# A change to a kernel

A Trainium2 kernel in raw Bass. Each change is traced through the code before it is run; then its result is given, and at the end why.

## The inputs

From the reference program:

~~~python
kernel_name = 'mk_seq_postln_d2_jaxref_r8_af3cf1'
~~~

The reference program's inputs, by name, type and shape:

~~~text
L0_attn_hidden_states: float32 [2, 1024, 128]
L0_attn_in_proj_w: float32 [512, 128]
L0_attn_conv_w: float32 [256, 4]
L0_attn_conv_b: float32 [256]
L0_attn_out_proj_w: float32 [128, 256]
L0_attn_log_dt: float32 [256]
L0_attn_A_re: float32 [256, 16]
L0_attn_A_im: float32 [256, 16]
L0_attn_C_re: float32 [256, 16]
L0_attn_C_im: float32 [256, 16]
L0_attn_D_skip: float32 [256]
L0_ffn_router_w: float32 [128, 64]
L0_ffn_router_b: float32 [64]
L0_ffn_w1: float32 [64, 128, 32]
L0_ffn_b1: float32 [64, 32]
L0_ffn_w2: float32 [64, 32, 128]
L0_ffn_b2: float32 [64, 128]
L0_ffn_sw1: float32 [2, 128, 256]
L0_ffn_sb1: float32 [2, 256]
L0_ffn_sw2: float32 [2, 256, 128]
L0_ffn_sb2: float32 [2, 128]
L1_attn_norm1_w: float32 [128]
L1_attn_norm2_w: float32 [128]
L1_attn_g_wq: float32 [128, 128]
L1_attn_g_kv_down: float32 [128, 32]
L1_attn_g_k_up: float32 [32, 32]
L1_attn_g_v_up: float32 [32, 32]
L1_attn_g_wo: float32 [128, 128]
L1_attn_l_wq: float32 [128, 128]
L1_attn_l_wk: float32 [128, 32]
L1_attn_l_wv: float32 [128, 32]
L1_attn_l_wo: float32 [128, 128]
L1_ffn_Wr: float32 [128, 8]
L1_ffn_br: float32 [8]
L1_ffn_W1: float32 [8, 128, 512]
L1_ffn_W2: float32 [8, 512, 128]
~~~

## The kernel

This version passes the check below. Parts that the changes do not touch are left out, as marked.

~~~python
import numpy as np
from contextlib import ExitStack
import concourse.bass as bass
from concourse import mybir
B, L, DM = 2, 1024, 128
T = B * L
CH = 512
NCH = T // CH
DIN, NST = 256, 16
MH = DIN // 128
Q = 32
NJ = L // Q
GC = 8
NG = MH * 32 // GC
# ... lines 15 to 18 left out
H, KVH, HD, LAT, WIN = 16, 4, 8, 32, 32
QL = 128 - WIN
NL = -(-L // QL)
LP = WIN + NL * QL
# ... lines 23 to 25 left out
EPS_LN, EPS_RMS = 1e-5, 1e-6
MAGIC = 12582912.0
TWO_PI = 6.283185
# ... lines 29 to 32 left out
K_Q31, K_MRE, K_MIM, K_LROW, K_JROW, K_SEL = 0, 1, 2, 3, 36, 68
K_MEAN, K_HEAD, K_DEN, K_ID, K_CAUS, K_BAND, K_N = 72, 200, 328, 456, 584, 712, 808
def constants():
# ... lines 36 to 66 left out
    first = np.tile(np.arange(E2, 0, -1, dtype=np.float32), (128, NT))
    kept = rope[:, :, :32].reshape(2, 2, 32, 2, CH)
    kept = np.concatenate([kept[:, :, :, n % 2] for n in range(NCH)], 2)
    rope = np.concatenate([rope, kept], 3).transpose(0, 2, 1, 3)
    return {"consts": c, "rope": rope, "sel1": sel1.reshape(128, -1),
            "sel2": sel2.reshape(2 * E2, -1), "first": first}
def lay_out(x):
# ... lines 74 to 83 stand in the diff
    for n in names:
        v = x[n].reshape(MH, 4, 32, NST).transpose(1, 3, 0, 2)
        by_state.append(np.broadcast_to(v[:, None], (4, 2, NST, MH, 32)).reshape(128, 64))
# ... lines 87 to 97 stand in the diff
                                 x["L0_ffn_sw1"].transpose(1, 0, 2).reshape(DM, -1)], 1)
    a["m1_b1"] = np.concatenate([x["L0_ffn_b1"].reshape(KB1, 128), x["L0_ffn_sb1"].reshape(KBS, 128)]).T
    w2 = np.concatenate([x["L0_ffn_w2"].reshape(KB1, 128, DM), x["L0_ffn_sw2"].reshape(KBS, 128, DM)])
    a["m1_w2"] = w2.transpose(1, 0, 2).reshape(128, -1)
    a["m1_b2"] = np.concatenate([x["L0_ffn_b2"], x["L0_ffn_sb2"]])
    swap = np.arange(128) ^ 1
# ... lines 104 to 120 left out
def spread(ap, axis, n):
    dims = [list(d) for d in ap.ap]
    return bass.AP(tensor=ap.tensor, offset=ap.offset, ap=dims[:axis] + [[0, n]] + dims[axis:])
def build(nc, dram, out, stages=99):
    f32, f32r, bf16, i32 = (mybir.dt.float32, mybir.dt.float32r, mybir.dt.bfloat16, mybir.dt.int32)
    ALU, ACT, AX = mybir.AluOpType, mybir.ActivationFunctionType, mybir.AxisListType
    ADD, SUB, MUL = ALU.add, ALU.subtract, ALU.mult
    stack = ExitStack()
    def sem(name):
        return stack.enter_context(nc.semaphore(name))
    def sb(name, shape, dt=f32):
        return stack.enter_context(nc.sbuf_tensor(name, shape, dt))
    with stack:
        cst = sb("cst", [128, K_N])
        X = sb("X", [128, T])
        xn = sb("xn", [128, B, LP])
        work = sb("work", [128, 4 * T + 256])
        dev, sq, y0 = (work[:, n * T:(n + 1) * T] for n in range(3))
        wts = {name: sb("w_" + name, list(dram[name].shape)) for name in dram
               if name.split("_")[0] in ("r1", "m1", "norm", "g", "l", "r2", "sel2", "first")
# ... lines 141 to 148 stand in the diff
        def place(at, *shape, dt=f32):
            n = int(np.prod(shape))
            words = n // (2 if dt == bf16 else 1)
            assert at + words <= AREA, (at, shape)
            v = arena[:, at:at + words]
            if dt != f32:
                v = v.bitcast(dt)
            names = "abcd"[:len(shape)]
            return v.rearrange(f"p ({' '.join(names)}) -> p {' '.join(names)}",
                               **{k: s for k, s in zip(names, shape)})
# ... lines 159 to 170 left out
        def halve(eng, high, low, value, done):
            link(eng, eng.tensor_copy(high, value))
            eng.tensor_tensor(low, value, high.bitcast(f32), SUB).then_inc(done, 1)
# ... lines 174 to 178 left out
        def const(at, n, rows=128):
            return cst[0:rows, at:at + n]
        chain = {}
        def link(eng, ins):
            s = chain[eng.engine]
            s[1] += 1
            ins.then_inc(s[0], 1)
            eng.wait_ge(s[0], s[1])
        for e, n in ((nc.vector, "vector_step"), (nc.scalar, "scalar_step"), (nc.gpsimd, "pool_step")):
            chain[e.engine] = [sem(n), 0]
        consts_in, first_in, par_in, wout_in = sem("consts_in"), sem("first_in"), sem("par_in"), sem("wout_in")
        m1_in, attn_in, m2_in = sem("m1_in"), sem("attn_in"), sem("m2_in")
        resid_ready = sem("resid_ready")
# ... lines 192 to 197 left out
        def tok(c):
            return slice(c * CH, (c + 1) * CH)
        def xn_tok(c):
            return xn[:, c // 2, WIN + c % 2 * CH:WIN + (c % 2 + 1) * CH]
        def pe_norm(pe, k, rms):
            if not rms:
                for c in range(NCH):
                    pe.wait_ge(resid_ready, NCH * resid_index[k] + c + 1)
# ... lines 206 to 211 left out
        def act_norm(act, k, rms):
            for c in range(NCH):
                if rms:
                    if k == 2:
                        act.wait_ge(normed, NCH * k - NCH + c + 1)
                    else:
                        act.wait_ge(resid_ready, NCH * resid_index[k] + c + 1)
# ... lines 219 to 223 left out
            for c in range(NCH):
                act.wait_ge(var_ready, NCH * k + c + 1)
                link(act, act.activation(y0[:, tok(c)], bank[4 + c][:, :], ACT.Ln,
                                         bias=eps[:, rms:rms + 1]))
                act.activation(y0[:, tok(c)], y0[:, tok(c)], ACT.Exp, scale=-0.5).then_inc(guess_ready, 1)
# ... lines 229 to 232 left out
        def dve_norm(dve, k, rms):
            if not rms:
                for c in range(NCH):
                    dve.wait_ge(mean_ready, ln_index[k] * NCH + c + 1)
                    dve.tensor_tensor(dev[:, tok(c)], X[:, tok(c)], bank[c][:, :], SUB).then_inc(dev_ready, 1)
            for c in range(NCH):
                dve.wait_ge(guess_ready, NCH * k + c + 1)
                y = y0[:, tok(c)]
                rsqrt_step(dve, y, bank[4 + c][:, :], sq[:, tok(c)], EPS_RMS if rms else EPS_LN)
                if rms:
                    dve.scalar_tensor_tensor(xn_tok(c), X[:, tok(c)], wts["norm_w"][:, k - 2:k - 1], y, MUL, MUL)\
                        .then_inc(normed, 1)
                else:
# ... lines 246 to 319 stand in the diff
                pe.wait_ge(xq_ready, m + 1)
                if k >= 2:
                    pe.wait_ge(uv_used, k - 1)
                for w, b0 in ((EU, 0), (EV, 2)):
                    for c in range(GC):
                        for g in range(4):
                            r = slice(32 * g, 32 * g + 32)
                            ins = pe.matmul(bank[b0 + k % 2][r, 64 * c:64 * c + 64], w[r, 32 * m + c0 + c, :],
                                            xq[r, m, :, c0 + c], start=True, stop=True)
                ins.then_inc(uv_ready, 1)
            def to_outputs(k):
                m, c0 = k // 4, GC * (k % 4)
# ... lines 332 to 338 stand in the diff
                    mc = 32 * m + c0 + c
                    for g in range(4):
                        r = slice(32 * g, 32 * g + 32)
                        o = bank[4 + k % 2][r, 64 * c:64 * c + 64]
                        pe.matmul(o, TP[r, mc, :], xq[r, m, :, c0 + c], start=True, stop=False)
# ... lines 344 to 351 stand in the diff
                if k + 1 < NG:
                    to_states(k + 1)
                to_outputs(k)
            for c in range(NCH):
                pe.wait_ge(gated, NCH * (MH - 1) + c + 1)
                if c == 0:
                    pe.wait_ge(wout_in, 16)
                    pe.wait_ge(y_copied, NG)
                for m in range(MH):
# ... lines 361 to 382 stand in the diff
            k, r, p = tmp
            link(dve, dve.tensor_scalar(x, x, -150.0, 88.0, ALU.max, ALU.min))
            link(dve, dve.tensor_scalar(k, x, LOG2E, MAGIC, MUL, ADD))
            link(dve, dve.tensor_scalar(k, k, MAGIC, None, SUB))
            link(dve, dve.scalar_tensor_tensor(r, k, -LN2H, x, MUL, ADD))
            link(dve, dve.scalar_tensor_tensor(r, k, -LN2L, r, MUL, ADD))
            link(dve, dve.tensor_scalar(p, r, 1 / 5040, None, MUL))
            for co in (1 / 720, 1 / 120, 1 / 24, 1 / 6, 0.5, 1.0):
                link(dve, dve.scalar_tensor_tensor(p, p, co, r, ADD, MUL))
            link(dve, dve.tensor_scalar(scale_i, k, -127.0, 127.0, ALU.max, ADD))
            link(dve, dve.tensor_scalar(scale_i, scale_i, 23, None, ALU.logical_shift_left))
            s = scale_i.bitcast(f32)
            link(dve, dve.tensor_tensor(p, p, s, MUL))
            if em1 is not None:
                link(dve, dve.tensor_scalar(r, s, 1.0, None, SUB))
                link(dve, dve.tensor_tensor(em1, p, r, ADD))
            link(dve, dve.tensor_tensor(ex, p, s, ADD))
        def to_turns(dve, f, w, k):
            link(dve, dve.tensor_scalar(k, w, 1 / (2 * np.pi), MAGIC, MUL, ADD))
            link(dve, dve.tensor_scalar(k, k, MAGIC, None, SUB))
            for part in (C1, C2, C3):
                link(dve, dve.scalar_tensor_tensor(w, k, -part, w, MUL, ADD))
            return dve.tensor_scalar(f, w, 1 / (2 * np.pi), None, MUL)
        def wrap(dve, v, k):
# ... lines 407 to 444 stand in the diff
            link(dve, dve.tensor_tensor(NI, EA, SN2, MUL))
            link(dve, dve.tensor_tensor(t1, are, are, MUL))
            link(dve, dve.tensor_tensor(t2, aim, aim, MUL))
            link(dve, dve.tensor_tensor(t1, t1, t2, ADD))
            link(dve, dve.reciprocal(t3, t1))
            def cmul(re, im, ar, ai, br, bi, conj):
                link(dve, dve.tensor_tensor(t1, ar, br, MUL))
                link(dve, dve.tensor_tensor(t2, ai, bi, MUL))
# ... lines 453 to 456 left out
            cmul(DBR, DBI, NR, NI, are, aim, True)
            link(dve, dve.tensor_tensor(DBR, DBR, t3, MUL))
            link(dve, dve.tensor_tensor(DBI, DBI, t3, MUL))
            cmul(CR, CI, DBR, DBI, cre, cim, False)
            link(dve, dve.tensor_scalar(t1, CI, mim, -2.0, MUL, MUL))
            link(dve, dve.tensor_scalar(t2, CR, mre, 2.0, MUL, MUL))
            link(dve, dve.tensor_tensor(p1, t1, t2, ADD))
            link(dve, dve.tensor_scalar(t1, CI, mre, -2.0, MUL, MUL))
# ... lines 465 to 581 stand in the diff
        best = place(4096, NT, 8)
        rowv = place(4224, 3, NT)
        cwt = place(4352, T)
# ... lines 585 to 591 stand in the diff
        W0 += 128 * (NB1 + KB1)
        sel1 = place_half(W0, KB1, 128)
        W0 += 128 * KB1
        w1_halves = [place_half(W0 + 128 * NB1 * n, NB1, 128) for n in range(2)]
        W0 += 128 * NB1 * 2
        w2_halves = [place_half(W0, NB1, 128), place_half(W0 - 128 * (NB1 * 3 + KB1 * 2), NB1, 128)]
        W0 += 128 * NB1
        x_halves = [[place_half(W0 + CH * (2 * n + a), CH) for a in range(2)] for n in range(2)]
# ... lines 600 to 604 left out
        before = [sum(kb < KB1 for c, kb in steps1[:n]) for n in range(len(steps1) + 1)]
# ... lines 606 to 617 left out
        def sp_moe1(sp):
            names = [n for n in wts]
            for n in names:
                sp.dma_start(wts[n][:, :], dram[n]).then_inc(m1_in, 16)
            sp.wait_ge(y_ready, NG)
            sp.dma_start(m1_w2, dram["m1_w2"].rearrange("p (a b) -> p a b", b=128)).then_inc(late_in, 16)
            sp.dma_start(sel1_f, dram["sel1"].rearrange("p (a b) -> p a b", b=128)).then_inc(late_in, 16)
        def pe_moe1(pe):
# ... lines 626 to 662 left out
            def down(n):
                c, kb = steps1[n]
                if n == first_of[c] and c >= 2:
                    pe.wait_ge(resid_ready, NCH + c - 1)
# ... lines 667 to 709 left out
        def act_moe1(act):
            act.wait_ge(soft_in, 2)
            act.activation(logits, logits, ACT.Exp).then_inc(soft_out, 1)
            for n in range(len(steps1) + 1):
# ... lines 714 to 728 left out
                if n >= 1 and steps1[n - 1][1] < KB1:
# ... lines 730 to 732 left out
                    act.activation(h_halves[m % 3][0], hidw[m % 3], ACT.Copy).then_inc(high_done, 1)
        down_done = sem("down_done")
        def dve_moe1(dve):
# ... lines 736 to 745 left out
            dve.tensor_tensor(logits, logits, spread(rowv[:, 0], 2, E1), SUB).then_inc(soft_in, 1)
# ... lines 747 to 759 left out
            for g in range(NCH):
# ... lines 761 to 764 left out
                dve.tensor_tensor(o[64:128], w[64:128, :], o[64:128].bitcast(f32), SUB).then_inc(cwt_split, 1)
            def result(c):
                dve.wait_ge(m1_out, c + 1)
                dve.tensor_tensor(X[:, tok(c)], X[:, tok(c)], bank[6 + c % 2][:, :], ADD).then_inc(resid_ready, 1)
# ... lines 769 to 802 left out
        in9 = [sem(f"relayout_in{b}") for b in range(B)]
# ... lines 804 to 808 left out
        def pool_attn(pool):
            pool.wait_ge(x_split, NCH)
            pool.wait_ge(normed, 2 * NCH)
            for b in range(B):
# ... lines 813 to 816 left out
                pool.memset(q9[b][0:64, :, L:NL * QL], 0.0).then_inc(pads, 1)
                pool.wait_ge(pads, b + 1)
            for c in range(NCH):
                pool.tensor_copy(x_in[:, tok(c)], X[:, tok(c)]).then_inc(x_kept, 1)
            pool_parts(pool, 0)
            for c in range(NCH):
                pool.wait_ge(x_kept, c + 1)
                pool.wait_ge(normed, NCH * 3 + c + 1)
                pool.tensor_tensor(X[:, tok(c)], X[:, tok(c)], x_in[:, tok(c)], ADD).then_inc(x_added, 1)
            pool_parts(pool, 1)
            pool_core(pool)
        def pool_parts(pool, n):
            for i in range(NIT + 1):
                if i < NIT:
                    j = NIT * n + i
                    pool.wait_ge(high_ready, j + 1)
                    pool.tensor_tensor(rot[i], rot[i], parts[slot_of[j]][:, 0], SUB).then_inc(rest_ready, 1)
# ... lines 834 to 850 left out
        def sp_attn(sp, n):
# ... lines 852 to 855 left out
            sp.dma_start(rope, dram["rope"][n]).then_inc(rope_in, 16)
# ... lines 857 to 883 left out
        def pe_proj(pe, n):
# ... lines 885 to 899 left out
            def project(i):
                j = NIT * n + i
                b0, b1 = item_banks(i)
# ... lines 903 to 929 left out
        def act_proj(act, n):
            if n == 0:
                for c in range(NCH):
                    act.wait_ge(lat_ready, c + 1)
                    act.activation(lat[:, tok(c)], bank[c % 2][0:LAT, :], ACT.Copy).then_inc(lat_copied, 1)
            def squares(i):
# ... lines 936 to 939 left out
                act.activation(rsq[i % 2], rot[i], ACT.Square).then_inc(rsq_ready, 1)
            def part(i, m):
# ... lines 942 to 945 left out
                act.activation(parts[slot_of[j]][:, m], rot[i], ACT.Copy).then_inc((high_ready, mid_ready)[m], 1)
            squares(0)
            squares(1)
            for i in range(NIT + 2):
                if i < NIT:
# ... lines 951 to 955 left out
                    act.activation(rgs[i % 2], rgs[i % 2], ACT.Exp, scale=-0.5).then_inc(gs_ready, 1)
# ... lines 957 to 962 left out
        def dve_proj(dve, n):
# ... lines 964 to 977 left out
            def rotate(i):
                j = NIT * n + i
                b0, b1 = item_banks(i)
                at = L if i == 0 else (i - 1) % 2 * CH
# ... lines 982 to 987 left out
                dve.tensor_tensor(r, r, rot2, ADD).then_inc(rot_ready, 1)
# ... lines 989 to 1026 left out
        def pe_core(pe, n):
# ... lines 1028 to 1069 left out
            def outputs(o):
                at, full, cols, g = wo_group(n, o)
                pe.wait_ge(on_ready, base_o[n] + o + 1)
                if at == 0 and g >= 1:
                    if n == 0:
                        pe.wait_ge(resid_ready, NCH * 2 + g)
                    elif (g - 1) % 3 == 0:
                        pe.wait_ge(added, (g - 1) // 3 + 1)
                    else:
                        pe.wait_ge(resid_ready, NCH * 3 + (g - 1) // 3 * 2 + (g - 1) % 3)
# ... lines 1080 to 1096 left out
        def act_core(act, n):
            U, E, w = units(n), ends(n), width[n]
            for u in range(len(U) + D_GUESS):
                for hp in range(2 if u < len(U) else 0):
# ... lines 1101 to 1105 left out
                    act.activation(p, two[hp][:, :, 0:4 * w], ACT.Exp, scale=HD ** -0.5).then_inc(exp_done, 1)
                if n == 1 and u - D_GUESS in E:
# ... lines 1108 to 1113 left out
                    act.activation(r, r, ACT.Exp, scale=-1.0).then_inc(guessed, 1)
# ... lines 1115 to 1131 left out
        def dve_core(dve, n):
# ... lines 1133 to 1141 left out
            for u in range(len(U) + D_OUT[n]):
# ... lines 1143 to 1166 left out
                if u - D_OUT[n] in E:
                    o = E[u - D_OUT[n]]
                    at, full, (x0, x1), g = wo_group(n, o)
                    if full:
# ... lines 1171 to 1173 left out
                        ins.then_inc(resid_ready if n == 0 or g % 3 > 0 else added, 1)
# ... lines 1175 to 1199 left out
        def sp_moe2(sp):
            sp.wait_ge(pv_done, UG + NL)
            sp.dma_start(m2_w1, dram["m2_w1"]).then_inc(m2_in, 16)
            sp.dma_start(m2_w2, dram["m2_w2"].rearrange("p (a b) -> p a b", b=128)).then_inc(m2_in, 16)
        def pe_moe2(pe):
# ... lines 1205 to 1230 left out
            def up(m):
# ... lines 1232 to 1237 left out
                at = FF2 * e + 128 * k
                product(pe, bank[1 + m % 4][:, :], [w[:, at:at + 128] for w in up_halves], xe[n % 2],
                        True, True).then_inc(up2_ready, 1)
            def down(m):
                n, k = m // KBE, m % KBE
                c, e = n // E2, n % E2
                if e == 0 and k == 0 and c >= 2:
                    pe.wait_ge(resid_ready, NCH * 4 + c - 1)
# ... lines 1246 to 1286 left out
        def dve_moe2(dve):
# ... lines 1288 to 1298 left out
            dve.tensor_tensor(mk2[:, :, E2:], mk2[:, :, 0:E2], spread(mrow[:, 0], 2, E2), MUL).then_inc(mk_ready, 1)
            for c in range(NCH):
                dve.wait_ge(mt_ready, c + 1)
                link(dve, dve.tensor_copy(mt[0:16, tok(c)], bank[1 + c % 2][0:16, :]))
                dve.tensor_copy(mtb[0:16, tok(c)], mt[0:16, tok(c)]).then_inc(mt_copied, 1)
            for c in range(NCH):
                dve.wait_ge(pb_ready, c + 1)
                dve.tensor_copy(pbx[:, tok(c)], bank[1 + c % 2][:, :]).then_inc(pb_copied, 1)
            def result(c):
# ... lines 1308 to 1310 left out
                dve.tensor_tensor(X[:, tok(c)], X[:, tok(c)], t, ADD).then_inc(resid_ready, 1)
# ... lines 1312 to 1322 left out
            for m in range(NCH * E2 * KBE):
# ... lines 1324 to 1327 left out
                dve.tensor_tensor(low, ge[m % 4], high.bitcast(f32), SUB).then_inc(gelu_split, 1)
# ... lines 1329 to 1338 left out
        def _(sp):
# ... lines 1340 to 1349 left out
            if stages >= 4:
                n_norms = 6
            for c in range(NCH):
                sp.wait_ge(normed, NCH * (n_norms - 1) + c + 1)
                sp.dma_start(out[:, tok(c)], X[:, tok(c)]).then_inc(sem_out, 16)
            sp.wait_ge(m2_in, 32) if stages >= 3 else None
# ... lines 1356 to 1361 stand in the diff
                pool_attn(pool)
            if stages >= 4:
                pool_moe2(pool)
        @block.tensor
        def _(pe):
            pe_ssm(pe)
# ... lines 1368 to 1373 left out
                    pe_norm(pe, 2 + n, True)
                    pe_proj(pe, n)
                    pe_core(pe, n)
                pe_norm(pe, 4, False)
            if stages >= 4:
                pe_moe2(pe)
# ... lines 1380 to 1389 stand in the diff
                act_norm(act, 1, 0)
            if stages >= 3:
                for n in range(2):
                    act_norm(act, 2 + n, 1)
                    act_proj(act, n)
                    act_core(act, n)
# ... lines 1396 to 1416 left out
def kernel(**inputs):
# ... lines 1418 to 1421 left out
    dram = {k[3:]: nc.dram_tensor(k, v.shape, mybir.dt.from_np(v.dtype), kind="ExternalInput").ap()
# ... lines 1423 to 1427 left out
~~~

## The check

Each version is built for the chip and then run in the instruction-level simulator with its race detector on. The run must end, and the outputs must be finite and agree with the reference within bounds. A version can fail by a data race, a semaphore race, a deadlock, NaN or inf, wrong values, a read of memory that it has not written, or a refusal by the build. The simulator fills memory that was never written with NaN and refuses most reads of bytes that still belong to an earlier tile. The race detector takes semaphore waits and drains, with what follows from them, as order. Queue order serves between TensorE's matmuls and transposes, except in the row-tile case below; on another engine it does not order a compute instruction's write after an earlier compute instruction's read, whatever the distance. It also counts as data races, when nothing orders them, two engines on one PSUM bank and 32-partition quadrant, reads included; two matmuls from different row tiles of one tiling mode into one bank and quadrant; and two Pool instructions in which different Q7 cores both read or both write the same 16 partitions, the cores being counted from each operand's start partition. A wait on an engine's compute instruction covers its earlier compute instructions. Most reads of SBUF or PSUM bytes last written under another tensor's name are refused, padding included.

## Change 1, to the kernel above

~~~diff
--- before.py
+++ after.py
@@ -74,10 +74,10 @@
     a = {}
     a["h_t"] = x["L0_attn_hidden_states"].reshape(T, DM).T
     a["w_in"] = x["L0_attn_in_proj_w"].T
-    cw = x["L0_attn_conv_w"].reshape(MH, 128, 4)
-    cb = x["L0_attn_conv_b"].reshape(MH, 128, 1)
-    ds = x["L0_attn_D_skip"].reshape(MH, 128, 1)
-    a["ssm_col"] = np.concatenate([cw, cb, ds], 2).transpose(1, 0, 2).reshape(128, -1)
+    taps = x["L0_attn_conv_w"].T.reshape(1, -1)
+    a["conv_row"] = np.broadcast_to(taps, (128, 4 * DIN))
+    a["ssm_bias"] = x["L0_attn_conv_b"].reshape(MH, 128).T
+    a["d_skip"] = x["L0_attn_D_skip"].reshape(MH, 4, 32).transpose(1, 0, 2).reshape(4, 64)
     a["w_out"] = x["L0_attn_out_proj_w"].T.reshape(MH, 128, DM).transpose(1, 0, 2).reshape(128, -1)
     names = ("L0_attn_A_re", "L0_attn_A_im", "L0_attn_C_re", "L0_attn_C_im")
     by_state = []
@@ -87,11 +87,6 @@
     ld = x["L0_attn_log_dt"].reshape(MH, 4, 32).transpose(1, 0, 2)
     ld = np.broadcast_to(ld[:, None], (4, 32, MH, 32)).reshape(128, 64)
     a["par_state"] = np.concatenate(by_state + [ld], 1)
-    by_step = []
-    for n in names[:2]:
-        v = x[n].reshape(MH, 4, 32, NST).transpose(1, 0, 2, 3)
-        by_step.append(np.broadcast_to(v[:, None], (4, 32, MH, 32, NST)).reshape(128, -1))
-    a["par_step"] = np.concatenate(by_step, 1)
     a["r1_w"] = x["L0_ffn_router_w"]
     a["r1_b"] = np.broadcast_to(x["L0_ffn_router_b"], (128, E1))
     a["m1_w1"] = np.concatenate([x["L0_ffn_w1"].transpose(1, 0, 2).reshape(DM, -1),
@@ -141,8 +136,8 @@
                and name != "m1_w2"}
         two = [stack.enter_context(nc.psum_tensor(f"banks{i}", [128, 2, CH], f32)) for i in range(4)]
         bank = [two[i // 2][:, i % 2, :] for i in range(8)]
-        eps = sb("eps", [128, 2])
-        ssm_col = sb("ssm_col", [128, MH * 6])
+        eps = sb("eps", [128, 3])
+        ssm_bias = sb("ssm_bias", [128, MH])
         w_out = sb("w_out", [128, MH * 128])
         with nc.sbuf_tensor("arena", [128, AREA], f32) as arena:
             pass
@@ -246,74 +241,83 @@
                     dve.tensor_tensor(X[:, tok(c)], dev[:, tok(c)], y, MUL).then_inc(normed, 1)
         ln_index = {0: 0, 1: 1, 4: 2, 5: 3}
         resid_index = {0: 0, 1: 1, 3: 2, 4: 3, 5: 4}
-        eps_set = sem("eps_set")
         sem_out = sem("sem_out")
-        h_t = X
-        w_in = place(0, 512)
         u = place(0, MH, T)
         at = MH * T
-        w_in = place(at, 512); at += 512
-        sz = place(at, MH, T); at += MH * T
-        xpad = place(at, MH, B, L + 3)
-        y_t = place(at, MH, B * NJ, Q); at += MH * B * (L + 3)
+        w_in = place(at, 2 * DIN); at += 2 * DIN
+        sz = place(at, MH, T)
+        conv_row = place(at, 4, DIN)
+        w_conv = place(at + 4 * DIN, 4, DIN); at += MH * T
+        kpad = place(at, 64, 64)[0:4]
+        y_t = place(at, MH, B * NJ, Q); at += MH * T
         EU = place(at, 64, 32); at += 2048
         EV = place(at, 64, 32); at += 2048
         F1 = place(at, 64, Q + 1); at += 64 * (Q + 1)
-        F2 = place(at, 64, Q + 1); at += 64 * (Q + 1)
         TP = place(at, 64, Q); at += 2048
         cos_j = place(at, 64, NJ); at += 2048
         sin_j = place(at, 64, NJ); at += 2048
-        rho_g = place(at, GC * B * NJ); at += 512
-        pa = place(at, GC * B * NJ); at += 512
-        pb_ = place(at, GC * B * NJ); at += 512
+        rho_g = [place(at + 512 * n, GC * B * NJ) for n in range(2)]; at += 1024
+        pa, pb_, pc, pd = (place(at + 512 * n, GC * B * NJ) for n in range(4)); at += 2048
         hc = [place(at + 512 * n, GC, B, NJ) for n in range(2)]; at += 1024
-        hs = [place(at + 512 * n, GC, B, NJ) for n in range(2)]; at += 1024
         par_state = place(at, 5, 64); at += 320
-        small = place(at, 26, 64); at += 26 * 64
+        d_skip = place(at, 64)[0:4]; at += 64
+        small = place(at, 28, 64); at += 28 * 64
         tmpw = [work[:, n * 2112:(n + 1) * 2112] for n in range(4)]
+        v2, m2, s2, h2 = (w.rearrange("p (c l) -> p c l", l=Q + 1) for w in tmpw)
         xq = work[:, 0:MH * T].rearrange("p (m b c) -> p m b c", m=MH, c=32)
         ysb = work[:, MH * T:2 * MH * T].rearrange("p (m b c) -> p m b c", m=MH, c=32)
-        par_step = sz
-        par_step = place(MH * T + 512 + MH * T, 2, 64, NST)
-        kpad = place(0, 64, 64)[0:4]
         kd = nc.dram_tensor("taps", (4, 64, 64), f32, kind="Internal").ap()
-        xz_ready, xz_out = sem("xz_ready"), sem("xz_out")
-        conv_done, u_ready, xq_ready = sem("conv_done"), sem("u_ready"), sem("xq_ready")
-        tables = sem("tables")
+        h_in, weights_in, d_in, w_conv_ready = (sem(n) for n in ("h_in", "w_in_in", "d_skip_in", "w_conv_ready"))
+        xz_ready, xz_out, xq_ready = sem("xz_ready"), sem("xz_out"), sem("xq_ready")
+        rates_ready = sem("rates_ready")
+        turns_ready = sem("turns_ready")
+        mag_arg, block_turns = sem("mag_arg"), sem("block_turns")
+        kpad_clear, rho_ready = sem("kpad_clear"), sem("rho_ready")
         looked_up = sem("looked_up")
+        blocks_looked_up = sem("blocks_looked_up")
         f_ready, e_ready, taps_ready, taps_copied = sem("f_ready"), sem("e_ready"), sem("taps_ready"), sem("taps_copied")
         taps_out, toeplitz_in = sem("taps_out"), sem("toeplitz_in")
         uv_ready, uv_used, state_ready, y_ready, y_copied = (
             sem(n) for n in ("uv_ready", "uv_used", "state_ready", "y_ready", "y_copied"))
         gated, out_ready = sem("gated"), sem("out_ready")
-        coef_ready = sem("coef_ready")
         def sp_ssm(sp):
+            sp.dma_start(par_state, dram["par_state"].rearrange("p (a b) -> p a b", a=5)).then_inc(par_in, 16)
             sp.dma_start(cst[:, :], dram["consts"]).then_inc(consts_in, 16)
-            sp.dma_start(par_state, dram["par_state"].rearrange("p (a b) -> p a b", a=5)).then_inc(par_in, 16)
-            sp.dma_start(par_step, dram["par_step"].rearrange("p (a b c) -> p a b c", a=2, c=NST)).then_inc(par_in, 16)
-            sp.dma_start(h_t[:, :], dram["h_t"]).then_inc(first_in, 16)
-            sp.dma_start(w_in, dram["w_in"]).then_inc(first_in, 16)
-            sp.dma_start(ssm_col[:, :], dram["ssm_col"]).then_inc(first_in, 16)
+            sp.dma_start(w_in, dram["w_in"]).then_inc(weights_in, 16)
+            sp.dma_start(conv_row, dram["conv_row"].rearrange("p (k c) -> p k c", k=4)).then_inc(weights_in, 16)
+            for b in range(B):
+                sp.dma_start(xn[:, b, WIN:WIN + L], dram["h_t"][:, L * b:L * b + L]).then_inc(h_in, 16)
+            sp.dma_start(ssm_bias[:, :], dram["ssm_bias"]).then_inc(h_in, 16)
+            sp.dma_start(X[:, :], dram["h_t"]).then_inc(first_in, 16)
+            sp.dma_start(d_skip, dram["d_skip"]).then_inc(d_in, 16)
             sp.dma_start(w_out[:, :], dram["w_out"]).then_inc(wout_in, 16)
-            sp.wait_ge(taps_copied, 5)
+            sp.wait_ge(taps_copied, 1)
             sp.dma_start(kd, kpad[:, :, :]).then_inc(taps_out, 16)
             sp.wait_ge(taps_out, 16)
             for q in range(Q):
                 sp.dma_start(TP[q::Q], kd[:, :, Q - 1 - q:2 * Q - 1 - q]).then_inc(toeplitz_in, 16)
         def pe_ssm(pe):
-            pe.wait_ge(first_in, 48)
-            for m in range(2 * MH):
-                for c in range(NCH):
-                    n = NCH * m + c
-                    if n >= 4:
-                        pe.wait_ge(xz_out, n - 3)
-                    pe.matmul(bank[n % 4][:, :], w_in[:, 128 * m:128 * m + 128], h_t[:, tok(c)],
-                              start=True, stop=True).then_inc(xz_ready, 1)
+            pe.wait_ge(h_in, 48)
+            pe.wait_ge(w_conv_ready, 3)
+            for n in range(2 * MH * NCH):
+                m, c = n // NCH, n % NCH
+                if n >= 8:
+                    pe.wait_ge(xz_out, n - 7)
+                if m < MH:
+                    at = WIN + c % 2 * CH
+                    for k in range(4):
+                        ins = pe.matmul(bank[n % 8][:, :], w_conv[:, k, 128 * m:128 * m + 128],
+                                        xn[:, c // 2, at + k - 3:at + k - 3 + CH], start=(k == 0), stop=(k == 3))
+                else:
+                    ins = pe.matmul(bank[n % 8][:, :], w_in[:, 128 * m:128 * m + 128], xn_tok(c), start=True, stop=True)
+                ins.then_inc(xz_ready, 1)
             pe.wait_ge(f_ready, 1)
+            pe.wait_ge(xz_out, 12)
             for n in range(4):
-                pe.matmul(bank[4 + n][0:4, :], const(K_SEL, 4), F1[:, 16 * n:16 * n + 16, 0:Q],
+                pe.matmul(bank[n][0:4, :], const(K_SEL, 4), F1[:, 16 * n:16 * n + 16, 0:Q],
                           start=True, stop=True).then_inc(taps_ready, 1)
             pe.wait_ge(e_ready, 1)
+            pe.wait_ge(taps_copied, 1)
             pe.wait_ge(xz_out, 16)
             def to_states(k):
                 m, c0 = k // 4, GC * (k % 4)
@@ -332,7 +336,6 @@
                 pe.wait_ge(state_ready, k + 1)
                 if k == 0:
                     pe.wait_ge(toeplitz_in, 16 * Q)
-                    pe.wait_ge(taps_copied, 5)
                 if k >= 2:
                     pe.wait_ge(y_copied, k - 1)
                 for c in range(GC):
@@ -344,8 +347,7 @@
                     for g in range(4):
                         r = slice(32 * g, 32 * g + 32)
                         o = bank[4 + k % 2][r, 64 * c:64 * c + 64].rearrange("p (b j) -> p b j", b=B)[:, :, 1:NJ]
-                        pe.matmul(o, F1[r, mc, 1:Q + 1], hc[k % 2][r, c, :, 0:NJ - 1], start=False, stop=False)
-                        ins = pe.matmul(o, F2[r, mc, 1:Q + 1], hs[k % 2][r, c, :, 0:NJ - 1], start=False, stop=True)
+                        ins = pe.matmul(o, F1[r, mc, 1:Q + 1], hc[k % 2][r, c, :, 0:NJ - 1], start=False, stop=True)
                 ins.then_inc(y_ready, 1)
             to_states(0)
             for k in range(NG):
@@ -361,22 +363,63 @@
                     ins = pe.matmul(bank[4 + c][:, :], w_out[:, 128 * m:128 * m + 128], sz[:, m, tok(c)],
                                     start=(m == 0), stop=(m == MH - 1))
                 ins.then_inc(out_ready, 1)
-        def lookup(act, n, dst, src, func, **kw):
-            act.wait_ge(tables, n)
-            act.activation(dst, src, func, **kw).then_inc(looked_up, 1)
+        def pool_ssm(pool):
+            pool.memset(kpad, 0.0).then_inc(kpad_clear, 1)
+            pool.wait_ge(kpad_clear, 1)
+            pool.wait_ge(consts_in, 16)
+            pool.wait_ge(rates_ready, 1)
+            pool.tensor_tensor(m2, spread(A2, 2, Q + 1), spread(const(K_LROW, Q + 1), 1, 64), MUL).then_inc(mag_arg, 1)
+            pool.wait_ge(turns_ready, 1)
+            link(pool, pool.tensor_tensor(sin_j, spread(FR2, 2, NJ), spread(const(K_JROW, NJ), 1, 64), MUL))
+            link(pool, pool.tensor_scalar(cos_j, sin_j, MAGIC, MAGIC, ADD, SUB))
+            pool.tensor_tensor(sin_j, sin_j, cos_j, SUB).then_inc(block_turns, 1)
+            pool.wait_ge(f_ready, 1)
+            for k in range(NG):
+                if k >= 2:
+                    pool.wait_ge(state_ready, k - 1)
+                at = 32 * (k // 4) + GC * (k % 4)
+                r = rho_g[k % 2]
+                link(pool, pool.tensor_copy(r.rearrange("p (c n) -> p c n", c=GC),
+                                            spread(RHO[:, at:at + GC], 2, B * NJ)))
+                pool.memset(r.rearrange("p (s j) -> p s j", j=NJ)[:, :, 0:1], 0.0).then_inc(rho_ready, 1)
         def act_ssm(act):
-            for n in range(2 * MH * NCH):
+            def silu_x(n):
+                act.wait_ge(xz_ready, n + 1)
                 m, c = n // NCH, n % NCH
+                act.activation(u[:, m, tok(c)], bank[n][:, :], ACT.Silu, bias=ssm_bias[:, m:m + 1]).then_inc(xz_out, 1)
+            for n in range(NCH):
+                silu_x(n)
+            act.wait_ge(mag_arg, 1)
+            act.activation(m2, m2, ACT.Exp).then_inc(looked_up, 1)
+            act.preload_act_table_set("silu_and_others")
+            act.wait_ge(turns_ready, 1)
+            act.activation(SN2, FR2, ACT.Sin, scale=TWO_PI).then_inc(looked_up, 1)
+            act.activation(SH2, FR2, ACT.Sin, scale=TWO_PI / 2).then_inc(looked_up, 1)
+            act.wait_ge(turns_ready, 2)
+            link(act, act.activation(h2, v2, ACT.Sin, scale=TWO_PI / 2))
+            act.activation(s2, v2, ACT.Sin, scale=TWO_PI).then_inc(looked_up, 1)
+            link(act, act.activation(h2, h2, ACT.Square, scale=2 ** 0.5))
+            act.activation(h2, h2, ACT.Identity, scale=-1.0, bias=eps[:, 2:3]).then_inc(looked_up, 1)
+            act.wait_ge(block_turns, 1)
+            link(act, act.activation(cos_j, sin_j, ACT.Sin, scale=TWO_PI / 2))
+            act.activation(sin_j, sin_j, ACT.Sin, scale=TWO_PI).then_inc(blocks_looked_up, 1)
+            link(act, act.activation(cos_j, cos_j, ACT.Square, scale=2 ** 0.5))
+            act.activation(cos_j, cos_j, ACT.Identity, scale=-1.0, bias=eps[:, 2:3]).then_inc(blocks_looked_up, 1)
+            for n in range(NCH, MH * NCH):
+                silu_x(n)
+            for n in range(MH * NCH, 2 * MH * NCH):
                 act.wait_ge(xz_ready, n + 1)
-                if m < MH:
-                    d = xpad[:, m, c // 2, 3 + c % 2 * CH:3 + (c % 2 + 1) * CH]
-                    if n == 0:
-                        act.wait_ge(tables, 4)
-                    act.activation(d, bank[n % 4][:, :], ACT.Copy).then_inc(xz_out, 1)
-                else:
-                    act.activation(sz[:, m - MH, tok(c)], bank[n % 4][:, :], ACT.Silu).then_inc(xz_out, 1)
-        (dt2, _a, A2, W2, FR2, K2, P2, S2, SN2, SH2, EA, EM1, NR, NI, DBR, DBI, CR, CI, RHO, p1, p2, t1, t2, t3, DT1, LD1) = (
-            small[:, i, :] for i in range(26))
+                m, c = n // NCH, n % NCH
+                act.activation(sz[:, m - MH, tok(c)], bank[n % 8][:, :], ACT.Silu).then_inc(xz_out, 1)
+            for k in range(NG):
+                m, c0 = k // 4, GC * (k % 4)
+                act.wait_ge(y_ready, k + 1)
+                act.activation(ysb[:, m, :, c0:c0 + GC],
+                               bank[4 + k % 2][:, :].rearrange("p (c t) -> p t c", c=GC), ACT.Copy).then_inc(y_copied, 1)
+        (dt2, W2, FR2, SN2, SH2, NR, NI, DBR, DBI, CR, CI, p1, p2, t1, t2, t3) = (small[:, i, :] for i in range(16))
+        rates, ex2, em2 = small[:, 16:18], small[:, 18:20], small[:, 20:22]
+        scaled_rates, exp_tmp, exp_scale = small[:, 22:24], [small[:, n:n + 2] for n in (24, 26)], small[:, 14:16]
+        A2, EA, EM1, RHO = rates[:, 0], ex2[:, 0], em2[:, 0], ex2[:, 1]
         are, aim, cre, cim, ldt = (par_state[:, i, :] for i in range(5))
         mre, mim, q31 = const(K_MRE, 1), const(K_MIM, 1), const(K_Q31, 1)
         def exact_exp(dve, x, ex, em1, tmp, scale_i):
@@ -407,38 +450,29 @@
             link(dve, dve.tensor_scalar(k, v, MAGIC, MAGIC, ADD, SUB))
             link(dve, dve.tensor_tensor(v, v, k, SUB))
         def dve_tables(dve):
-            dve.memset(eps[:, 0:1], EPS_LN).then_inc(eps_set, 1)
-            dve.memset(eps[:, 1:2], EPS_RMS).then_inc(eps_set, 1)
-            dve.memset(kpad[:, :, :], 0.0).then_inc(taps_copied, 1)
+            for n, v in enumerate((EPS_LN, EPS_RMS, 1.0)):
+                dve.memset(eps[:, n:n + 1], v)
             for side in (slice(0, WIN), slice(WIN + L, LP)):
-                dve.memset(xn[:, :, side], 0.0)
+                dve.memset(xn[:, :, side], 0.0).then_inc(w_conv_ready, 1)
+            dve.wait_ge(par_in, 16)
+            link(dve, dve.tensor_copy(t1, ldt))
+            exact_exp(dve, t1, dt2, None, (small[:, 24], small[:, 26], small[:, 27]), small[:, 25].bitcast(i32))
+            link(dve, dve.tensor_tensor(W2, dt2, aim, MUL))
+            dve.tensor_tensor(A2, dt2, are, MUL).then_inc(rates_ready, 1)
+            dve.wait_ge(rates_ready, 1)
+            dve.wait_ge(weights_in, 32)
+            dve.tensor_tensor(w_conv, conv_row, spread(w_in[:, 0:DIN], 1, 4), MUL).then_inc(w_conv_ready, 1)
+            to_turns(dve, FR2, W2, t1).then_inc(turns_ready, 1)
+            dve.wait_ge(turns_ready, 1)
             dve.wait_ge(consts_in, 16)
-            dve.wait_ge(par_in, 32)
-            ei = work[:, 0:64].bitcast(i32)
-            tmp = [work[:, 256 + 128 * i:256 + 128 * i + 64] for i in range(3)]
-            link(dve, dve.tensor_copy(t1, ldt))
-            exact_exp(dve, t1, dt2, None, tmp, ei)
-            link(dve, dve.tensor_tensor(A2, dt2, are, MUL))
-            link(dve, dve.tensor_tensor(W2, dt2, aim, MUL))
-            link(dve, dve.tensor_copy(t1, A2))
-            exact_exp(dve, t1, EA, EM1, tmp, ei)
-            link(dve, dve.tensor_scalar(t1, A2, float(Q), None, MUL))
-            exact_exp(dve, t1, RHO, None, tmp, ei)
-            to_turns(dve, FR2, W2, t1).then_inc(tables, 1)
-            dve.wait_ge(tables, 1)
-            a1, f1, v1, k1 = (w[:, 0:1024].rearrange("p (c n) -> p c n", n=NST) for w in tmpw)
-            mag1, s1, h1 = (w[:, 1024:2048].rearrange("p (c n) -> p c n", n=NST) for w in tmpw[:3])
-            dtb = spread(dt2, 2, NST)
-            link(dve, dve.tensor_tensor(a1, par_step[:, 0], dtb, MUL))
-            dve.tensor_tensor(f1, par_step[:, 1], dtb, MUL).then_inc(tables, 1)
-            dve.wait_ge(tables, 2)
-            link(dve, to_turns(dve, f1, f1, k1))
-            link(dve, dve.tensor_scalar(v1, f1, q31, None, MUL))
-            link(dve, dve.tensor_scalar(k1, v1, MAGIC, MAGIC, ADD, SUB))
-            dve.tensor_tensor(v1, v1, k1, SUB).then_inc(tables, 1)
-            dve.memset(xpad[:, :, :, 0:3], 0.0).then_inc(tables, 1)
-            dve.wait_ge(tables, 4)
-            dve.wait_ge(looked_up, 2)
+            lrow = spread(const(K_LROW, Q + 1), 1, 64)
+            link(dve, dve.tensor_tensor(v2, spread(FR2, 2, Q + 1), lrow, MUL))
+            link(dve, dve.tensor_scalar(s2, v2, MAGIC, MAGIC, ADD, SUB))
+            dve.tensor_tensor(v2, v2, s2, SUB).then_inc(turns_ready, 1)
+            link(dve, dve.tensor_copy(scaled_rates[:, 0], A2))
+            link(dve, dve.tensor_scalar(scaled_rates[:, 1], A2, float(Q), None, MUL))
+            exact_exp(dve, scaled_rates, ex2, em2, (exp_tmp[0], exp_tmp[1], small[:, 12:14]), exp_scale.bitcast(i32))
+            dve.wait_ge(looked_up, 3)
             link(dve, dve.scalar_tensor_tensor(t1, SH2, -2.0, SH2, MUL, MUL))
             link(dve, dve.tensor_tensor(t1, t1, EA, MUL))
             link(dve, dve.tensor_tensor(NR, t1, EM1, ADD))
@@ -465,117 +499,82 @@
             link(dve, dve.tensor_scalar(t2, CR, mim, -2.0, MUL, MUL))
             link(dve, dve.tensor_tensor(p2, t1, t2, ADD))
             dve.wait_ge(looked_up, 5)
-            link(dve, dve.scalar_tensor_tensor(h1, h1, -2.0, h1, MUL, MUL))
-            link(dve, dve.scalar_tensor_tensor(EU[:, :, 0:NST], h1, 1.0, mag1, ADD, MUL))
-            link(dve, dve.tensor_tensor(EU[:, :, NST:], s1, mag1, MUL))
-            link(dve, dve.tensor_scalar(EV[:, :, NST:], EU[:, :, 0:NST], -1.0, None, MUL))
-            dve.tensor_copy(EV[:, :, 0:NST], EU[:, :, NST:]).then_inc(e_ready, 1)
+            link(dve, dve.tensor_tensor(h2, h2, m2, MUL))
+            link(dve, dve.tensor_tensor(s2, s2, m2, MUL))
+            dve.tensor_tensor(F1, h2, spread(p1, 2, Q + 1), MUL)
+            link(dve, dve.tensor_tensor(m2, s2, spread(p2, 2, Q + 1), MUL))
+            dve.tensor_tensor(F1, F1, m2, ADD).then_inc(f_ready, 1)
+            dve.wait_ge(f_ready, 1)
+            back = [list(d) for d in h2.ap]
+            xr, yr = (bass.AP(tensor=a.tensor, offset=a.offset + Q - 1, ap=back[:2] + [[-1, Q]]) for a in (h2, s2))
+            eu, ev = (w[:, 0:2048].rearrange("p (c l) -> p c l", l=Q) for w in tmpw[:2])
+            link(dve, dve.tensor_scalar(eu, xr, mre, None, MUL))
+            dve.scalar_tensor_tensor(eu, yr, mim, eu, MUL, ADD)
+            link(dve, dve.tensor_scalar(ev, xr, mim, -1.0, MUL, MUL))
+            link(dve, dve.scalar_tensor_tensor(ev, yr, mre, ev, MUL, ADD))
+            flat = "p c l -> p (c l)"
+            dve.transpose(EU.rearrange(flat), eu.rearrange(flat))
+            dve.transpose(EV.rearrange(flat), ev.rearrange(flat)).then_inc(e_ready, 1)
             dve.wait_ge(e_ready, 1)
-            v2, m2, s2, h2 = (w.rearrange("p (c l) -> p c l", l=Q + 1) for w in tmpw)
-            lrow = spread(const(K_LROW, Q + 1), 1, 64)
-            dve.tensor_tensor(m2, spread(A2, 2, Q + 1), lrow, MUL).then_inc(tables, 1)
-            link(dve, dve.tensor_tensor(v2, spread(FR2, 2, Q + 1), lrow, MUL))
-            link(dve, dve.tensor_scalar(s2, v2, MAGIC, MAGIC, ADD, SUB))
-            dve.tensor_tensor(v2, v2, s2, SUB).then_inc(tables, 1)
-            jrow = spread(const(K_JROW, NJ), 1, 64)
-            link(dve, dve.tensor_tensor(sin_j, spread(FR2, 2, NJ), jrow, MUL))
-            link(dve, dve.tensor_scalar(cos_j, sin_j, MAGIC, MAGIC, ADD, SUB))
-            dve.tensor_tensor(sin_j, sin_j, cos_j, SUB).then_inc(tables, 1)
-            dve.wait_ge(looked_up, 8)
-            link(dve, dve.scalar_tensor_tensor(h2, h2, -2.0, h2, MUL, MUL))
-            link(dve, dve.scalar_tensor_tensor(h2, h2, 1.0, m2, ADD, MUL))
-            link(dve, dve.tensor_tensor(s2, s2, m2, MUL))
-            P1, P2b = spread(p1, 2, Q + 1), spread(p2, 2, Q + 1)
-            link(dve, dve.tensor_tensor(F1, h2, P1, MUL))
-            link(dve, dve.tensor_tensor(m2, s2, P2b, MUL))
-            dve.tensor_tensor(F1, F1, m2, ADD).then_inc(f_ready, 1)
-            link(dve, dve.tensor_tensor(F2, h2, P2b, MUL))
-            dve.wait_ge(f_ready, 1)
-            link(dve, dve.tensor_tensor(m2, s2, P1, MUL))
-            link(dve, dve.tensor_tensor(F2, F2, m2, SUB))
+            dve.wait_ge(xz_out, NCH)
+            dve.transpose(xq[:, 0].rearrange("p b c -> p (b c)"), u[:, 0, :]).then_inc(xq_ready, 1)
+            dve.wait_ge(kpad_clear, 1)
+            dve.wait_ge(d_in, 16)
             for n in range(4):
                 dve.wait_ge(taps_ready, n + 1)
-                dve.tensor_copy(kpad[:, 16 * n:16 * n + 16, Q - 1:2 * Q - 1],
-                                bank[4 + n][0:4, :].rearrange("p (c l) -> p c l", l=Q)).then_inc(taps_copied, 1)
-            dve.wait_ge(looked_up, 10)
-            link(dve, dve.scalar_tensor_tensor(cos_j, cos_j, -2.0, cos_j, MUL, MUL))
-            link(dve, dve.tensor_scalar(cos_j, cos_j, 1.0, None, ADD))
-        def act_tables(act):
-            a1, f1, v1 = (w[:, 0:1024].rearrange("p (c n) -> p c n", n=NST) for w in tmpw[:3])
-            mag1, s1, h1 = (w[:, 1024:2048].rearrange("p (c n) -> p c n", n=NST) for w in tmpw[:3])
-            lookup(act, 1, SN2, FR2, ACT.Sin, scale=TWO_PI)
-            lookup(act, 1, SH2, FR2, ACT.Sin, scale=TWO_PI / 2)
-            lookup(act, 3, s1, v1, ACT.Sin, scale=TWO_PI)
-            lookup(act, 3, h1, v1, ACT.Sin, scale=TWO_PI / 2)
-            lookup(act, 3, mag1, a1, ACT.Exp, scale=q31)
-        def act_tables2(act):
-            v2, m2, s2, h2 = (w.rearrange("p (c l) -> p c l", l=Q + 1) for w in tmpw)
-            lookup(act, 6, m2, m2, ACT.Exp)
-            lookup(act, 6, s2, v2, ACT.Sin, scale=TWO_PI)
-            lookup(act, 6, h2, v2, ACT.Sin, scale=TWO_PI / 2)
-            act.wait_ge(tables, 7)
-            act.activation(cos_j, sin_j, ACT.Sin, scale=TWO_PI / 2).then_inc(looked_up, 1)
-            act.wait_ge(looked_up, 9)
-            act.activation(sin_j, sin_j, ACT.Sin, scale=TWO_PI).then_inc(looked_up, 1)
+                ins = dve.tensor_copy(kpad[:, 16 * n:16 * n + 16, Q - 1:2 * Q - 1],
+                                      bank[n][0:4, :].rearrange("p (c l) -> p c l", l=Q))
+            link(dve, ins)
+            dve.tensor_tensor(kpad[:, :, Q - 1], kpad[:, :, Q - 1], d_skip, ADD).then_inc(taps_copied, 1)
+            dve.wait_ge(xz_out, MH * NCH)
+            dve.transpose(xq[:, 1].rearrange("p b c -> p (b c)"), u[:, 1, :]).then_inc(xq_ready, 1)
+            dve.wait_ge(blocks_looked_up, 2)
         def dve_ssm(dve):
-            dve.wait_ge(taps_out, 16)
-            for m in range(MH):
-                for b in range(B):
-                    n = B * m + b
-                    dve.wait_ge(xz_out, NCH * m + 2 * b + 2)
-                    o = u[:, m, L * b:L * b + L]
-                    col = ssm_col[:, 6 * m:6 * m + 6]
-                    link(dve, dve.tensor_scalar(o, xpad[:, m, b, 0:L], col[:, 0:1], None, MUL))
-                    for k in range(1, 4):
-                        ins = dve.scalar_tensor_tensor(o, xpad[:, m, b, k:k + L], col[:, k:k + 1], o, MUL, ADD)
-                        if k < 3:
-                            link(dve, ins)
-                    ins.then_inc(conv_done, 1)
-            for m in range(MH):
-                dve.wait_ge(u_ready, B * (m + 1))
-                dve.transpose(xq[:, m].rearrange("p b c -> p (b c)"), u[:, m, :]).then_inc(xq_ready, 1)
+            def turn_back(m):
+                dve.wait_ge(y_copied, 4 * (m + 1))
+                dve.wait_ge(taps_out, 16)
+                link(dve, dve.transpose(y_t[:, m].rearrange("p b c -> p (b c)"),
+                                        ysb[:, m].rearrange("p b c -> p (b c)")))
+            def gate(m):
+                yt = y_t[:, m].rearrange("p b c -> p (b c)")
+                dve.wait_ge(xz_out, NCH * (MH + m + 1))
+                for c in range(NCH):
+                    dve.tensor_tensor(sz[:, m, tok(c)], yt[:, tok(c)], sz[:, m, tok(c)], MUL).then_inc(gated, 1)
             for k in range(NG):
                 m, c0 = k // 4, GC * (k % 4)
                 cj = spread(cos_j[:, 32 * m + c0:32 * m + c0 + GC, :], 2, B)
                 sj = spread(sin_j[:, 32 * m + c0:32 * m + c0 + GC, :], 2, B)
                 g4 = "p (c b j) -> p c b j"
-                pa4, pb4 = pa.rearrange(g4, c=GC, b=B), pb_.rearrange(g4, c=GC, b=B)
-                rho4 = rho_g.rearrange("p (c b j) -> p c (b j)", c=GC, b=B)
-                link(dve, dve.tensor_copy(rho4, spread(RHO[:, 32 * m + c0:32 * m + c0 + GC], 2, B * NJ)))
+                pa4, pb4, pc4, pd4 = (v.rearrange(g4, c=GC, b=B) for v in (pa, pb_, pc, pd))
+                uk, vk = (bank[b0 + k % 2][:, :].rearrange(g4, c=GC, b=B) for b0 in (0, 2))
+                if k >= 1:
+                    dve.wait_ge(state_ready, k)
                 dve.wait_ge(uv_ready, k + 1)
-                link(dve, dve.tensor_tensor(pa4, bank[k % 2][:, :].rearrange(g4, c=GC, b=B), cj, MUL))
-                link(dve, dve.memset(rho_g.rearrange("p (s j) -> p s j", j=NJ)[:, :, 0:1], 0.0))
-                dve.tensor_tensor(pb4, bank[2 + k % 2][:, :].rearrange(g4, c=GC, b=B), sj, MUL).then_inc(uv_used, 1)
+                dve.tensor_tensor(pa4, uk, cj, MUL)
+                dve.tensor_tensor(pb4, vk, sj, MUL)
+                dve.tensor_tensor(pc4, vk, cj, MUL)
+                dve.tensor_tensor(pd4, uk, sj, MUL).then_inc(uv_used, 1)
                 dve.wait_ge(uv_used, k + 1)
-                link(dve, dve.tensor_tensor(pa, pa, pb_, ADD))
-                link(dve, dve.tensor_tensor_scan(pb_, rho_g, pa, 0.0, MUL, ADD))
+                dve.tensor_tensor(pa, pa, pb_, ADD)
+                link(dve, dve.tensor_tensor(pc, pc, pd, SUB))
+                dve.wait_ge(rho_ready, k + 1)
+                dve.tensor_tensor_scan(pb_, rho_g[k % 2], pa, 0.0, MUL, ADD)
+                link(dve, dve.tensor_tensor_scan(pd, rho_g[k % 2], pc, 0.0, MUL, ADD))
+                dve.tensor_tensor(pa4, pb4, cj, MUL)
+                link(dve, dve.tensor_tensor(pc4, pd4, sj, MUL))
                 if k >= 2:
                     dve.wait_ge(y_ready, k - 1)
-                link(dve, dve.tensor_tensor(hc[k % 2], pb4, cj, MUL))
-                dve.tensor_tensor(hs[k % 2], pb4, sj, MUL).then_inc(state_ready, 1)
-            for m in range(MH):
-                dve.wait_ge(y_copied, 4 * (m + 1))
-                link(dve, dve.transpose(y_t[:, m].rearrange("p b c -> p (b c)"),
-                                        ysb[:, m].rearrange("p b c -> p (b c)")))
-                yt = y_t[:, m].rearrange("p b c -> p (b c)")
-                for c in range(NCH):
-                    link(dve, dve.scalar_tensor_tensor(yt[:, tok(c)], u[:, m, tok(c)], ssm_col[:, 6 * m + 5:6 * m + 6],
-                                                       yt[:, tok(c)], MUL, ADD))
-                    dve.tensor_tensor(sz[:, m, tok(c)], yt[:, tok(c)], sz[:, m, tok(c)], MUL).then_inc(gated, 1)
+                dve.tensor_tensor(hc[k % 2], pa4, pc4, SUB).then_inc(state_ready, 1)
+                if k == 5:
+                    turn_back(0)
+                if k == 6:
+                    gate(0)
+            turn_back(1)
+            gate(1)
+            dve.wait_ge(first_in, 16)
             for c in range(NCH):
                 dve.wait_ge(out_ready, c + 1)
-                dve.tensor_tensor(X[:, tok(c)], h_t[:, tok(c)], bank[4 + c][:, :], ADD).then_inc(resid_ready, 1)
-        def act_ssm2(act):
-            for n in range(MH * B):
-                m, b = n // B, n % B
-                act.wait_ge(conv_done, n + 1)
-                o = u[:, m, L * b:L * b + L]
-                act.activation(o, o, ACT.Silu, bias=ssm_col[:, 6 * m + 4:6 * m + 5]).then_inc(u_ready, 1)
-            for k in range(NG):
-                m, c0 = k // 4, GC * (k % 4)
-                act.wait_ge(y_ready, k + 1)
-                act.activation(ysb[:, m, :, c0:c0 + GC],
-                               bank[4 + k % 2][:, :].rearrange("p (c t) -> p t c", c=GC), ACT.Copy).then_inc(y_copied, 1)
+                dve.tensor_tensor(X[:, tok(c)], X[:, tok(c)], bank[4 + c][:, :], ADD).then_inc(resid_ready, 1)
         logits = place(0, NT, E1)
         kept = place(1024, NT, E1)
         cw2 = place(2048, NT, 2, E1)
@@ -585,7 +584,7 @@
         cw_halves = place_half(6400, T)
         hid = [place(8448 + CH * n, CH) for n in range(3)]
         hidw = [place(9984 + CH * n, CH) for n in range(3)]
-        W0 = -(-(MH * T * 2 + 512 + MH * B * (L + 3)) // 8) * 8
+        W0 = MH * T * 3 + 512
         NB1 = KB1 + KBS
         m1_w2 = place(W0, NB1, 128)
         sel1_f = place(W0 + 128 * NB1, KB1, 128)
@@ -1356,6 +1355,7 @@
             sp.wait_ge(sem_out, 16 * NCH)
         @block.gpsimd
         def _(pool):
+            pool_ssm(pool)
             if stages >= 2:
                 pool_moe1(pool)
             if stages >= 3:
@@ -1380,10 +1380,7 @@
                 pe_norm(pe, 5, False)
         @block.scalar
         def _(act):
-            act_tables(act)
             act_ssm(act)
-            act_tables2(act)
-            act_ssm2(act)
             act_norm(act, 0, 0)
             if stages >= 2:
                 act_moe1(act)
~~~

### Trace

1. Diff in order.
- `lay_out`: `ssm_col` and `par_step` go; `conv_row`, `ssm_bias` and `d_skip` come.
- Tiles: `eps` gets a third column; `ssm_bias` is new.
- Arena: new map, `w_conv` and `conv_row` inside `sz`, `kpad` over `y_t`, two `rho_g`, `pc`/`pd`; `F2`/`hs`/`xpad` go.
- `sp_ssm`/`pe_ssm`: convolution by matmul over eight banks, taps in banks 0-3.
- `pool_ssm` is new; `act_ssm` is merged.
- `small` is renumbered, the exponent is batched over two rows, `EU`/`EV` come by transpose.
- `dve_ssm`: two scans, interleaved gating.
- `W0` is 12800; the block calls change.

2. Space. The new map ends at 12800 (`y_t`) + 4096 + 2112 + 2048 + 4096 + 1024 + 2048 + 1024 + 320 + 64 + 1792 = 31424 words. The old one reached 32844. `W0` falls from 12816 to 12800, exactly the end of `y_t`. Both fit.

3. Is the convolution the same? `conv_row` holds tap k of channel ch at [k, ch], and `w_conv` multiplies it by `w_in[:, 0:DIN]`. The matmul for tap k reads `xn` from `at + k - 3`. For c=0, k=0 that is column 29, inside the left pad that DVE clears; for c=1 it is 541, real data. `pe.wait_ge(w_conv_ready, 3)` counts two memsets plus the multiply, all on DVE. `h_in` 48 is the full count of three DMAs, `ssm_bias` included. DVE waits for `weights_in` 32, also a full count, before the product. Equal to projection followed by convolution.

4. Does `sz` destroy `w_conv` too early? ACT writes `sz` first at n=8, after `xz_ready` 9. That count comes after matmuls 0-7, the last readers of `w_conv`; the Trainium skill's PSUM page states that matmuls complete in program order. Closed.

5. Banks. At n=8 PE waits for `xz_out` 1, at n=15 for 8, each time the drain of the same bank. Taps use banks 0-3 after `xz_out` 12. State matmuls use them after `taps_copied` 1, which DVE raises after all four copies. Output matmuls take banks 4 and 5 after `xz_out` 16. Projection at the end waits for `y_copied` 8. No two engines meet in a bank.

6. Can the start lock up? PE needs `w_conv_ready` 3, which DVE gives without PE. ACT does n=0..3, then waits for `mag_arg` (Pool, after `rates_ready`), `turns_ready` 1 and 2, and `block_turns`. None of those needs a later PE step. DVE waits for `looked_up` 3, then 5, both raised in that ACT section. ACT then does n=4..15 and frees PE, which reaches the taps. No cycle.

7. Work buffers. Pool writes `m2`, ACT exponentiates it in place, DVE reads it after `looked_up` 5, which covers `s2` and `h2` too. DVE's scratch use of `s2` ends before `turns_ready` 2, which ACT awaits. `eu` and `ev` land over `v2` and `m2` after `f_ready` is waited. The unlinked `eu` update is covered by the two links on `ev` before the transposes. `xq[:, 0]` then overwrites `eu` after `e_ready`. All ordered.

8. Batched exponent. The temporaries are rows 24-25, 26-27, 12-13 (`p2`, `t1`) and 14-15 (`t2`, `t3`). `p2` is computed only later. Results are rows 18-19 and 20-21, so `EA`, `RHO` and `EM1` are distinct and written. Every step in `exact_exp` is linked. The earlier scalar call uses rows 24-27, also linked.

9. Cosine. `Square` with scale 2**0.5 gives 2h², and `Identity` with scale -1 and bias `eps[:, 2:3]` gives 1-2h². The column is memset to 1.0 by DVE well before `turns_ready`, which ACT waits for. Same for `cos_j`.

10. `EU`/`EV`. The reversed access starts at index 31 with step -1, so column t has power 31-t. Real rows hold the cosine and imaginary rows the sine for `eu`; `ev` holds sine and minus cosine. The 32 by 32 block transpose puts time on partitions and (part, state) on columns, which are the old columns.

11. Is dropping `F2` correct? On a real row `pb_` scans the real part b_re and `pd` the imaginary part b_im; on an imaginary row they are b_im and -b_re. Then `pa4 - pc4` gives b_re·cos - b_im·sin on real rows and b_im·cos + b_re·sin on imaginary rows. That is the full state, so `F1` alone gives the output.

12. Scan loop. k=0: four products, `uv_used` 1 waited; the in-place add is unlinked, but the link on `pc` covers it before the scan. k=5 waits for `state_ready` 5, covering the previous reads of `pa` and `pc`, and `y_ready` 4 before reusing `hc[1]`. k=7 waits for `y_ready` 6. Pool rewrites `rho_g[k%2]` after `state_ready` k-1, when the scans of k-2 are over. Its copy is linked before the memset, and `rho_ready` k+1 reaches DVE.

13. Does `turn_back(0)` at k=5 block? It needs `y_copied` 4, hence `to_outputs(3)`, hence `state_ready` 4 and `uv_used` 3, all past. `y_t` covers `kpad`, and `taps_out` 16 closes that. `gate(0)` needs `xz_out` 12, already met.

14. D skip. `kpad` index Q-1 is lag zero, since `TP[q]` at t reads index Q-1-q+t. The add follows a link and `d_in` 16, and `kpad` is cleared under `kpad_clear`. Group order (4, MH·32) matches `kpad`.

15. Later users. `m1_w2` is loaded at 12800 after `y_ready` 8, when `EU`, `F1`, `TP` and `hc` have had their last read, and `rho_g` and the scans precede `state_ready` 8. `X` is loaded under `first_in` 16, waited before the residual add.

16. Names. `eps_set`, `tables` and `lookup` disappear; no printed line outside the hunks uses them. The left-out lines cannot be checked. `preload_act_table_set` is a builder call whose legality no printed line shows; the Trainium skill says a wrong active set yields garbage, but that the compiler places a load before each activation that needs one.

17. Weighing. No fault was found. The riskiest new access is `w_conv` inside `sz`, closed by `act.wait_ge(xz_ready, n + 1)` at n=8. Residual doubt lies in the preload call and unseen uses of removed names. The forecast is a pass.

Verdict before the run: it passes the check (chance of passing: 80 in 100).

### Result

The version passed the check.

## Why change 1 passed

A near version failed with a data race:

~~~text
RaceCondition: Single-core race (core 0)
READ(cst) without proper synchronization with prior op WRITE(cst) that updates consts_in to 16, but this READ only waited on consts_in >= 0. The prior op is SDMA packets on HWDGE queue of SP (qSPDynamicHW) engines 0,1,2,3,4,5,6,7,8,9,10,11,12,13,14,15 (#1 on engine 0).
Prior Instruction I-53 :  SP DMACopy out=[dt.float32@cst_set:[[808, 128], [1, 808]]] in=[dt.float32@in_consts_set:[[808, 128], [1, 808]]] queue=qSPDynamicHW mode=Copy oob_is_err=True cce_op=AluOpType.bypass single_packet=False ant_dge_precooked=True  update:S[consts_in]+=16
[cut]
~~~

From that version to this one:

~~~diff
--- before.py
+++ after.py
@@ -367,4 +367,5 @@
             pool.memset(kpad, 0.0).then_inc(kpad_clear, 1)
             pool.wait_ge(kpad_clear, 1)
+            pool.wait_ge(consts_in, 16)
             pool.wait_ge(rates_ready, 1)
             pool.tensor_tensor(m2, spread(A2, 2, Q + 1), spread(const(K_LROW, Q + 1), 1, 64), MUL).then_inc(mag_arg, 1)
@@ -373,4 +374,5 @@
             link(pool, pool.tensor_scalar(cos_j, sin_j, MAGIC, MAGIC, ADD, SUB))
             pool.tensor_tensor(sin_j, sin_j, cos_j, SUB).then_inc(block_turns, 1)
+            pool.wait_ge(f_ready, 1)
             for k in range(NG):
                 if k >= 2:
@@ -391,4 +393,5 @@
             act.activation(m2, m2, ACT.Exp).then_inc(looked_up, 1)
             act.preload_act_table_set("silu_and_others")
+            act.wait_ge(turns_ready, 1)
             act.activation(SN2, FR2, ACT.Sin, scale=TWO_PI).then_inc(looked_up, 1)
             act.activation(SH2, FR2, ACT.Sin, scale=TWO_PI / 2).then_inc(looked_up, 1)
~~~

The easiest place to break is Pool's first table. `spread(const(K_LROW, Q + 1), 1, 64)` reads `cst`, which an SP DMA fills. Its other wait, `pool.wait_ge(rates_ready, 1)`, does not cover that DMA: DVE raises `rates_ready` after waiting only for `par_in` 16, and waits for `consts_in` later. `pool.wait_ge(consts_in, 16)` supplies the order, also for `K_JROW`.

The near version lacks it. Its message names a read of `cst`, the DMA that raises `consts_in` to 16, and a reader that had waited only for 0. The reading instruction is cut, so Pool's `m2` product is the likely one. The rule comes from the check and the message; the Trainium skill agrees that only the full 16 of a DMA means landed data. PE's `const(K_SEL, 4)` is covered through `f_ready`, which DVE raises after its own `consts_in` wait.

The near version also lacks two other waits. `act.wait_ge(turns_ready, 1)` orders ACT's read of `FR2`, since `mag_arg` follows only `rates_ready`. Pool's `f_ready` wait orders its read of `RHO` after `exact_exp`. What their absence alone gives is not run.

The trace in hindsight. The forecast rests on steps 2, 4 to 7, 12 and 13, whose counts stand on recount: `xz_ready` 9 at n=8, `looked_up` 5, `y_ready` 4 at k=5, and 31424 words. The trace omitted the deciding protection. Step 7 covers `m2` but not the `cst` operand beside it, and step 12 orders `rho_g` but not the source `RHO`, held by Pool's `f_ready` wait. Step 6 lists `turns_ready` only as a possible lock, not as the order for `FR2`. Step 16 rested on left-out lines and on a guess about `preload_act_table_set`; the pass settles both for build and simulator, and says nothing about the chip.

To carry over. When table work moves to another engine, check each operand's producer, DMA-loaded constants included, against that engine's own waits and what those waits imply; a semaphore from the old engine may be raised before that engine waited for the constants.
